# A change to a kernel

A Trainium2 kernel in raw Bass. Each change is traced through the code before it is run; then its result is given, and at the end why.

## The inputs

From the reference program:

~~~python
kernel_name = 'mk_audio_tower_d1_tok_audfeat512_r4_428c8b'
~~~

The reference program's inputs, by name, type and shape:

~~~text
x: float32 [16, 512, 128]
L0_tok_W0: float32 [128, 1024]
L0_tok_b0: float32 [128]
L0_tok_pos0: float32 [1, 127, 128]
L0_tok_W1: float32 [128, 2048]
L0_tok_b1: float32 [128]
L0_tok_pos1: float32 [1, 63, 128]
L0_tok_W2: float32 [128, 4096]
L0_tok_b2: float32 [128]
L0_tok_pos2: float32 [1, 31, 128]
L0_tok_scale_emb: float32 [3, 128]
L0_attn_w_qkv: float32 [384, 128]
L0_attn_w_agg: float32 [128, 128]
L0_attn_b_agg: float32 [128]
L0_ffn_expert_weights: float32 [1024, 2]
L0_ffn_expert_indices: int32 [1024, 2]
L0_ffn_w1: float32 [8, 128, 512]
L0_ffn_w2: float32 [8, 512, 128]
~~~

## The kernel

This version passes the check below. Parts that the changes do not touch are left out, as marked.

~~~python
from contextlib import ExitStack
import concourse.bass as bass
from concourse import mybir
F32 = mybir.dt.float32
F32R = mybir.dt.float32r
I32 = mybir.dt.int32
U32 = mybir.dt.uint32
ALU = mybir.AluOpType
ACT = mybir.ActivationFunctionType
AX_X = mybir.AxisListType.X
P = 128
BATCH, CTX = 16, 512
# ... lines 13 to 15 left out
N = sum(N_SCALE)
N0, N1 = P, N - P
TILE_N = (N0, N1)
NE = N + 1
NB = -(-N // 32)
TAPS = sum(PATCHES)
# ... lines 22 to 24 left out
HEADS, DH = 8, 16
HALF = HEADS // 2
EPS = 1e-5
PHASES = 4
T_FFN, TOP_K, EXPERTS, FFN = 1024, 2, 8, 512
FC = FFN // P
N_TILES = T_FFN * TOP_K // P + EXPERTS - 1
FFN_B = -(-T_FFN // N)
FJ = 2 * FFN_B
COLS = FJ * TOP_K
def ffn_rows(b, t):
    return max(0, min(TILE_N[t], T_FFN - N * b - P * t))
FFN_TILES = [(b, t) for b in range(FFN_B) for t in range(2) if ffn_rows(b, t)]
def table(b, t):
    return FFN_B * t + b
ROW = 132
ID, WEIGHT = P, P + 1
SPANS = (((0, N0),), ((0, 80), (80, N1)))
E0 = 7
ROUND_TILES = (3, 3, 3, 3, 3, 3, 3, 2)
ROUNDS = len(ROUND_TILES)
ROUND = max(ROUND_TILES)
TILES_BEFORE = [sum(ROUND_TILES[:n]) for n in range(ROUNDS + 1)]
assert TILES_BEFORE[-1] == N_TILES
WT_PARTS = ((0, 4), (4, 8), (8, 16), (16, 24), (24, 32), (32, 40), (40, 48), (48, 56))
X_SUBS = (2, 2)
X_PARTS = (tuple((0, 0, ph, ph + 1) for ph in range(PHASES))
           + tuple((g, sub, ph, ph + 2) for g, sub in ((0, 1), (1, 0), (1, 1)) for ph in (0, 2)))
def short(g, b0):
    return (0, g, ((0, 63, b0, 4), (63, 64, b0, 4))), (1, g, ((0, 63, b0, 4),))
UNITS = (*short(0, 0), (2, 0, ((0, 31, 0, 8),)), *short(0, 4), *short(1, 0), (2, 1, ((0, 31, 0, 8),)), *short(1, 4))
FIRST = 3
UNIT_AT = {0: 0, 1: 127, 2: 190}
# ... lines 58 to 65 stand in the diff
C_TILE = C_LT + 64
C_SGN = C_TILE + N_TILES * EXPERTS
C_LOW = C_SGN + 1
C_IDS = C_LOW + 1
C_SEL = C_IDS + COLS
C_UP = C_SEL + 2 * P
# ... lines 72 to 75 left out
def steps_of(u):
    scale, g, pieces = UNITS[u]
    if u == 0:
        return [(u, k, i, c) for k in range(3) for c in FIRST_TAPS for i in range(len(pieces))]
    return [(u, k, i, c) for i in range(len(pieces)) for k in range(3) for c in range(PATCHES[scale])]
LEFT = [s for u in range(FIRST, len(UNITS)) for s in steps_of(u)]
def unit_ends():
    ends, at = {}, 0
    for c in sorted(PLAN):
        for half in range(2):
            much = sum(PLAN[c][2:] if half else PLAN[c][:2])
            for s in LEFT[at:at + much]:
                if s == steps_of(s[0])[-1]:
                    assert s is LEFT[at + much - 1], (c, half, s)
                    ends[(c, half)] = s[0]
            at += much
    assert at == len(LEFT), (at, len(LEFT))
    return ends
UNIT_ENDS = unit_ends()
def units_for(b):
    return 1 + max(u for u, (scale, g, pieces) in enumerate(UNITS)
# ... lines 97 to 104 left out
def build(nc, x0, x1, wt, pos, bias, wqkv, wagg, bagg, consts, ew, ei, w1, w2, z0, out):
    with ExitStack() as ctx:
        def sb(name, shape, dt=F32):
            return ctx.enter_context(nc.sbuf_tensor(name, shape, dt))
        def sem(name):
            return ctx.enter_context(nc.semaphore(name))
# ... lines 111 to 129 left out
        q_hi = sb("q_hi", [P, 2, 2, NE], F32R)
        q_lo = sb("q_lo", [P, 2, 2, NE], F32R)
        k_a = sb("k_a", [P, 2, 2, NE], F32R)
        k_b = sb("k_b", [P, 2, 2, NE], F32R)
        v_aug = sb("v_aug", [P, 2, 2, HEADS, 32])
        nmax = sb("nmax", [P, 2, HALF, 32], F32R)
        probs = sb("probs", [P, 2, HALF, 2, NE])
# ... lines 137 to 143 left out
        idx_u = sb("idx_u", [P, N_TILES], U32)
# ... lines 145 to 153 left out
        te_f = sb("te_f", [P, N_TILES])
        te_i = sb("te_i", [P, N_TILES], I32)
        zero = sb("zero", [P, P])
        zs = sb("zs", [P, ROUND, ROW])
        slot_w = sb("slot_w", [P, N_TILES])
# ... lines 159 to 163 left out
        with nc.sbuf_tensor("counts", [P, 2, COLS, EXPERTS], F32) as counts, \
# ... lines 165 to 169 left out
                nc.sbuf_tensor("te_t", [P, N_TILES, EXPERTS], F32) as te_t:
            pass
        ahead = (ahead0, ahead1)
        h1k = sb("h1k", [P, FFN_B, 2, P])
# ... lines 174 to 190 left out
        w1_sb = sb("w1_sb", [P, EXPERTS, FFN])
        w2_sb = sb("w2_sb", [P, EXPERTS, FC, P])
        w1_now = sb("w1_now", [P, ROUND, FFN])
        w2_now = sb("w2_now", [P, ROUND, FC, P])
        hidT = sb("hidT", [P, ROUND, FC, P])
        zsT = sb("zsT", [P, ROUND, P])
        y_sb = sb("y_sb", [P, 2, ROUND, P])
        g_sb = sb("g_sb", [P, FJ, TOP_K, P])
        nmaxT = sb("nmaxT", [P, NE], F32R)
        sel_r = sb("sel_r", [P, 2, P], F32R)
# ... lines 201 to 206 stand in the diff
        y_dram = nc.dram_tensor("y_rows", (T_FFN * TOP_K + N_TILES * P, P), F32, kind="Internal").ap()
        ident = c_sb[:, C_IDENT:C_IDENT + P]
        consts_in, small_in = sem("consts_in"), sem("small_in")
        wqkv_in, agg_in = sem("wqkv_in"), sem("agg_in")
        idx_in, ew_in = sem("idx_in"), sem("ew_in")
# ... lines 212 to 215 left out
        pads_set, psum_set = sem("pads_set"), sem("psum_set")
# ... lines 217 to 231 left out
        s2_done, probs_ready = sem("s2_done"), sem("probs_ready")
        pv_done, o_raw_ready, o_tok_ready = sem("pv_done"), sem("o_raw_ready"), sem("o_tok_ready")
        rden_ready, o_ready, oT_ready = sem("rden_ready"), sem("o_ready"), sem("oT_ready")
        agg_done, h1_ready = sem("agg_done"), sem("h1_ready")
# ... lines 236 to 239 left out
        stats2_ready, mv2_ready = sem("stats2_ready"), sem("mv2_ready")
        eps2_added, rstd2_ready, z2_ready = sem("eps2_added"), sem("rstd2_ready"), sem("z2_ready")
        z2_twice, idx_ready, slot_w_ready = sem("z2_twice"), sem("idx_ready"), sem("slot_w_ready")
        y_in = [sem(f"y_in{t}") for t in range(2)]
        scattered = [sem(f"scattered{i}") for i in range(2)]
# ... lines 245 to 250 stand in the diff
        @block.sync
        def _(sp):
            def load_wt(n):
                lo, hi = WT_PARTS[n]
                sp.dma_start(w_raw[:, lo:hi], wt[:, lo:hi]).then_inc(wt_in[n], 16)
# ... lines 256 to 284 left out
            sp.dma_start(w1_sb[:], w1.rearrange("e h f -> h e f")).then_inc(w1_in, 16)
            sp.dma_start(w2_sb[:], w2.rearrange("e (c p) d -> p e c d", p=P)).then_inc(w2_in, 16)
            def store_h1(b):
                sp.wait_ge(h1_ready, b + 1)
# ... lines 289 to 291 left out
                sp.dma_start(out[b][N0:N, :], h1[0:N1, b % 2, 1, :]).then_inc(stored[b % 2], 16)
            def load_zs(n):
                if n:
                    sp.wait_ge(zs_turned, n)
                    sp.wait_ge(idx_ready, n)
                    sp.wait_ge(slot_w_ready, n)
                sp.dma_start(zs[:, 0:ROUND_TILES[n], :],
                             z_dram[TILES_BEFORE[n] * P:TILES_BEFORE[n + 1] * P, :].rearrange("(i p) d -> p i d", p=P)
                             ).then_inc(zs_in, 16)
            def load_y():
                for i in range(2):
# ... lines 303 to 309 stand in the diff
                        sp.dma_start(g[lo:hi, 0:FFN_B - 1],
                                     y[0:whole].rearrange("(b n) d -> n b d", n=N)[P * t + lo:P * t + hi]
                                     ).then_inc(y_in[t], 16)
                    sp.dma_start(g[0:last, FFN_B - 1],
                                 y[whole + P * t:whole + P * t + last]).then_inc(y_in[t], 16)
            for c in range(BATCH + 1):
# ... lines 316 to 319 left out
                    load_zs(0)
                if n == 0:
                    load_zs(1)
                if 0 <= n < ROUNDS - 2:
                    load_zs(n + 2)
# ... lines 325 to 331 stand in the diff
                                         h1k[lo:hi, :, t, :]).then_inc(final_out, 16)
                if c > FFN_B:
                    store_h1(c - 1)
            sp.wait_ge(final_out, 16 * sum(len(spans) for spans in SPANS))
            for i in range(2):
                sp.wait_ge(stored[i], 32 * len([b for b in range(FFN_B, BATCH) if b % 2 == i]))
        @block.gpsimd
        def _(pool):
# ... lines 340 to 343 left out
            for part in (q_hi, q_lo, k_a, k_b):
                g.memset(part[:, :, :, N:NE].bitcast(F32), 0.0)
# ... lines 346 to 351 left out
            def stage1(b):
# ... lines 353 to 355 left out
                g.tensor_tensor(var_eps[:], mv[:, :, 1], eps_t[:], ALU.add).then_inc(eps_added, 1)
                pool.wait_ge(eps_added, b + 1)
                g.tensor_tensor(rstd[:], var_eps[:], mhalf_t[:], ALU.pow).then_inc(rstd_ready, 1)
            def keep_h(b):
                pool.wait_ge(z_ready, b * 2 + 2)
                if b > 3:
                    pool.wait_ge(h1_ready, b - 3)
                g.tensor_tensor(hb[:, b % 4], h_sb[:], bagg_sb[:].unsqueeze(1).to_broadcast([P, 2, P]),
                                ALU.add).then_inc(hb_ready, 1)
            def ffn_rstd(b):
                pool.wait_ge(mv2_ready, 2 * b + 2)
                g.tensor_tensor(var_eps2[:], mv2[:, :, 1], eps_t[:], ALU.add).then_inc(eps2_added, 1)
# ... lines 368 to 382 left out
            def scatter(b, t, k):
                n, col = ffn_rows(b, t), table(b, t) * TOP_K + k
                g.indirect_dma_start(
                    z_dram, bass.IndirectOffsetOnAxis(ap=slot_u[0:n, col:col + 1], axis=0),
                    z2[0:n, b % 2, t, k, :], None).then_inc(scattered[b % 2], 16)
            def first_scores(b, blk):
                pool.wait_ge(s1_done, 2 * b + blk + 1)
            def second_scores(b, blk):
                pool.wait_ge(s2_done, 2 * b + blk + 1)
# ... lines 392 to 399 stand in the diff
                                     y_sb[:, n % 2, i, :], None).then_inc(y_out[n % 2], 16)
            def fetch_w1(n, lo, hi):
                if not 0 <= n < ROUNDS:
                    return
                for i in range(lo, min(hi, ROUND_TILES[n])):
                    e = pool.value_load(te_i[0:1, TILES_BEFORE[n] + i:TILES_BEFORE[n] + i + 1],
                                        min_val=0, max_val=EXPERTS - 1)
                    if n:
                        pool.wait_ge(hid_done, TILES_BEFORE[n - 1] + i + 1)
                    g.tensor_copy(w1_now[:, i, :],
                                  w1_sb[:, bass.ds(e, 1), :].rearrange("p a f -> p (a f)")).then_inc(w1_ready, 1)
            def fetch_w2(n):
                if not 0 <= n < ROUNDS:
                    return
                for i in range(ROUND_TILES[n]):
                    e = pool.value_load(te_i[0:1, TILES_BEFORE[n] + i:TILES_BEFORE[n] + i + 1],
                                        min_val=0, max_val=EXPERTS - 1)
                    if n:
# ... lines 418 to 430 stand in the diff
                    pool.wait_ge(w1_in, 16)
                    pool.wait_ge(tok_done, len(UNITS))
                    fetch_w1(0, 0, ROUND)
                paced = c < BATCH - 1
                if 0 <= b - 1 < FFN_B - 1:
# ... lines 436 to 440 left out
                if 0 <= b < FFN_B:
# ... lines 442 to 448 left out
                    if b == FFN_B - 1:
                        scatter(b, 1, 0)
                if 0 < n <= ROUNDS and paced:
# ... lines 452 to 455 left out
                if 0 < n <= ROUNDS and paced:
# ... lines 457 to 460 left out
                if b == FFN_B - 1:
# ... lines 462 to 465 left out
                if n >= 0:
                    fetch_w1(n + 1, 2, ROUND)
                if 0 < n <= ROUNDS and paced:
                    second_scores(c, 1)
                scatter_y(n - 1, 2)
                if 0 <= b < FFN_B - 1:
                    second_scores(c, 1)
# ... lines 473 to 480 stand in the diff
            def h_copy(b):
                act.wait_ge(h_turned, b + 1)
                if b:
                    act.wait_ge(hb_ready, b)
                    act.wait_ge(z_ready, 2 * b)
# ... lines 486 to 493 left out
            def k_high(b):
                act.wait_ge(k_done, b + 1)
                s.activation(k_a[:, b % 2, :, 0:N], m_ps[:, 1, 0:2 * N].rearrange("p (u n) -> p u n", u=2),
                             ACT.Copy, scale=c_sb[:, C_SGN:C_SGN + 1]).then_inc(k_hi_ready, 1)
            def exps(b, blk):
                n = TILE_N[blk]
                act.wait_ge(s2_done, 2 * b + blk + 1)
                for f in range(2):
                    s.activation(probs[0:n, blk, 2 * f:2 * f + 2].rearrange("p t u n -> p t (u n)"),
                                 s_ps[0:n, 2 * f:2 * f + 2, 0:2 * NE], ACT.Exp,
                                 scale=DH ** -0.5).then_inc(probs_ready, 1)
            def half_nmaxT_copy(b):
                act.wait_ge(max_placed, b + 1)
                s.copy(nmaxT[0:64], e_ps[0:64, 0:NE]).then_inc(max_half, 1)
            def o_raw_copy(b):
                act.wait_ge(pv_done, b + 1)
                if b:
                    act.wait_ge(o_tok_ready, b)
                s.copy(o_raw[:].rearrange("p r j i -> p r (j i)")[:, :, 0:N],
                       m_ps[:, 0, 0:2 * N].rearrange("p (r n) -> p r n", r=2)).then_inc(o_raw_ready, 1)
            def last_v_copy(b):
# ... lines 515 to 525 stand in the diff
                    return
                act.wait_ge(hid_done, TILES_BEFORE[n] + i + 1)
                s.activation(hidT[:, i].rearrange("p c s -> p (c s)"), e_ps[:] if i % 2 else m_ps[:, 1, :],
                             ACT.Gelu).then_inc(hidT_ready, 1)
            def load_table(func):
                s.activation(warm[func][:], c_sb[:, C_SGN:C_SGN + 1], func)
            def hi_w(n):
                lo, hi = WT_PARTS[n]
                act.wait_ge(wt_in[n], 16)
                s.copy(w_hi[:, lo:hi], w_raw[:, lo:hi]).then_inc(w_hi_ready, 1)
# ... lines 536 to 543 left out
            for m in range(2):
                lo, hi = WT_PARTS[m]
                s.dma_start(w_raw[:, lo:hi], wt[:, lo:hi]).then_inc(wt_in[m], 16)
# ... lines 547 to 560 left out
            counts_copy()
            act.wait_ge(consts_in, 16)
            load_table(ACT.Exp)
            act.wait_ge(pads_set, 1)
            for c in range(-2, BATCH):
                n = c - E0
# ... lines 567 to 573 stand in the diff
                    zT_copy(c + 1)
                if n == 0:
                    o_raw_copy(c - 1)
                if experts:
                    load_table(ACT.Gelu)
                gelu(n, 0)
                if c - 1 >= 0 and n != 0:
                    o_raw_copy(c - 1)
# ... lines 582 to 593 left out
                    hi_x(6)
                    hi_x(7)
                if c == 0:
                    hi_x(8)
                    hi_x(9)
                if 0 <= c < BATCH:
# ... lines 600 to 609 stand in the diff
        def _(dve):
            v = nc.vector
            v.memset(m_ps[:], 0.0).then_inc(psum_set, 1)
            def hT_evac(u):
                scale, g, pieces = UNITS[u]
                bank = s_ps[:, u] if u < FIRST else e_ps
                dve.wait_ge(tok_done, u + 1)
                at = 0
                for i, (first, n, b0, nb) in enumerate(pieces):
                    a = UNIT_AT[scale] + first
                    size = GROUP // X_SUBS[g]
                    subs = max(1, nb // size)
                    ps = bank[:, at:at + n * nb].rearrange("p (s n b) -> p s b n", s=subs, n=n)
                    at += n * nb
                    ins = v.tensor_tensor(
                        hT[:, g, b0:b0 + nb, a:a + n].rearrange("p (s b) n -> p s b n", s=subs), ps,
                        comb[:, a:a + n].unsqueeze(1).unsqueeze(1).to_broadcast([P, subs, nb // subs, n]),
                        ALU.add)
                ins.then_inc(hT_ready, 1)
            def lo_w(n):
                lo, hi = WT_PARTS[n]
                dve.wait_ge(w_hi_ready, n + 1)
                v.tensor_tensor(w_lo[:, lo:hi], w_raw[:, lo:hi], w_hi[:, lo:hi].bitcast(F32),
# ... lines 633 to 646 left out
            def prepare_comb():
                dve.wait_ge(small_in, 32)
                for i in range(3):
                    cs = comb[:, N_AT[i]:N_AT[i] + N_SCALE[i]]
                    v.tensor_scalar(cs, cs, bias_sb[:, i:i + 1], bias_sb[:, 3 + i:4 + i], ALU.add,
                                    ALU.add).then_inc(comb_ready, 1)
# ... lines 653 to 661 left out
            def route_ahead():
                dve.wait_ge(counts_ready, 1)
                link(v.tensor_copy(ahead[0][:, 16:], counts[:, 0]))
                at = 0
                for d in (1, 2, 4, 8, 16):
                    link(v.tensor_tensor(ahead[1 - at][:, 16:], ahead[at][:, 16:],
                                         ahead[at][:, 16 - d:16 + COLS - d], ALU.add))
                    at = 1 - at
            def route_tiles():
# ... lines 671 to 673 left out
                link(v.tensor_reduce(tiles_e[:], cmp_t[:], AX_X, ALU.add))
                link(v.tensor_tensor(lt_t[:], tiles_e[:].unsqueeze(1).to_broadcast([P, EXPERTS, EXPERTS]),
                                     c_sb[:, C_LT:C_LT + 64].rearrange("p (e f) -> p e f", f=EXPERTS), ALU.mult))
                link(v.tensor_reduce(base_e[:], lt_t[:], AX_X, ALU.add))
                link(v.tensor_tensor(end_e[:], base_e[:], tiles_e[:], ALU.add))
                link(v.tensor_scalar(base_s[:], base_e[:], float(P), None, ALU.mult))
            def route_slots():
                link(v.tensor_tensor(rank[:], ahead[1][:, 15:15 + COLS, :], counts[:, 1], ALU.add))
                link(v.tensor_tensor(rank[:], rank[:], base_s[:].unsqueeze(1).to_broadcast([P, COLS, EXPERTS]), ALU.add))
                v.tensor_tensor(te_t[:], end_e[:].unsqueeze(1).to_broadcast([P, N_TILES, EXPERTS]),
                                c_sb[:, C_TILE:C_TILE + N_TILES * EXPERTS].rearrange("p (i e) -> p i e", e=EXPERTS),
                                ALU.is_le)
                link(v.tensor_tensor(rank[:], rank[:], onehot[:], ALU.mult))
                v.tensor_reduce(te_f[:], te_t[:], AX_X, ALU.add)
                link(v.tensor_reduce(slot_f[:], rank[:], AX_X, ALU.add))
# ... lines 689 to 706 left out
            def k_unit(b):
                dve.wait_ge(k_hi_ready, b + 1)
                unit = c_sb[:, C_SEL:C_UP].rearrange("p (u n) -> p u n", u=2)[:, :, 0:1]
                v.scalar_tensor_tensor(out=k_b[:, b % 2, :, 0:N], in0=k_a[:, b % 2, :, 0:N].bitcast(F32),
                                       scalar=c_sb[:, C_UP:C_UP + 1], in1=unit.to_broadcast([P, 2, N]),
                                       op0=ALU.mult, op1=ALU.add).then_inc(k_b_ready, 1)
            def k_low(b):
                dve.wait_ge(k_hi_ready, b + 1)
                v.scalar_tensor_tensor(out=k_a[:, b % 2, :, 0:N],
                                       in0=m_ps[:, 1, 0:2 * N].rearrange("p (u n) -> p u n", u=2),
                                       scalar=c_sb[:, C_LOW:C_LOW + 1], in1=k_a[:, b % 2, :, 0:N].bitcast(F32),
                                       op0=ALU.mult, op1=ALU.add).then_inc(k_ready, 1)
# ... lines 719 to 724 left out
            def maxima(b, blk):
                n = TILE_N[blk]
                dve.wait_ge(s1_done, 2 * b + blk + 1)
                for f in range(2):
                    src = s_ps[0:n, 2 * f:2 * f + 2, 0:2 * NE].rearrange("p t (u n) -> p t u n", u=2)[:, :, :, 0:N]
                    v.tensor_reduce(nmax[0:n, blk, 2 * f:2 * f + 2, DH:DH + 2], src, AX_X, ALU.max,
                                    negate=True).then_inc(max_ready, 1)
            def last_maxima(b):
                for i, (banks, f, blk) in enumerate(zip(FIRSTS, (0, 0, 1, 1), (0, 1, 0, 1))):
                    n = TILE_N[blk]
                    dve.wait_ge(s1_done, 2 * b + i + 1)
                    src = pair_of(banks)[0:n, :, 0:2 * NE].rearrange("p t (u n) -> p t u n", u=2)[:, :, :, 0:N]
                    v.tensor_reduce(nmax[0:n, blk, 2 * f:2 * f + 2, DH:DH + 2], src, AX_X, ALU.max,
                                    negate=True).then_inc(max_ready, 1)
            def take_max(b):
                dve.wait_ge(max_placed, b + 1)
                v.scalar_tensor_tensor(out=q_lo[:, b % 2, :, 0:N], in0=q_lo[:, b % 2, :, 0:N].bitcast(F32),
                                       scalar=c_sb[:, C_UP:C_UP + 1],
                                       in1=m_ps[:, 2, 0:N].unsqueeze(1).to_broadcast([P, 2, N]),
                                       op0=ALU.mult, op1=ALU.add).then_inc(max_in, 1)
            def nmaxT_copy(b):
                dve.wait_ge(max_placed, b + 2)
                v.tensor_copy(nmaxT[64:P], e_ps[64:P, 0:NE]).then_inc(nmaxT_ready, 1)
# ... lines 748 to 761 left out
            def residual(b):
                dve.wait_ge(agg_done, b + 1)
                dve.wait_ge(hb_ready, b + 1)
                if b < FFN_B:
                    dst = h1k[:, b]
                else:
                    dst = h1[:, b % 2]
                    if b - 2 >= FFN_B:
                        dve.wait_ge(stored[b % 2], 32 * ((b - FFN_B) // 2))
                src = e_ps[:, 2 * P:4 * P] if b == BATCH - 2 else m_ps[:, 2, 0:2 * P]
# ... lines 772 to 778 stand in the diff
                    dve.wait_ge(pv_done, b + 1 + r)
                    v.transpose(o_tok[:, r].rearrange("p j i -> p (j i)"), m_ps[:, r, 0:32 * NB]).then_inc(o_tok_ready, 1)
                    dve.wait_ge(o_tok_ready, b + 1 + r)
                    v.reciprocal(rden[:, r], o_tok[:, r, :, DH]).then_inc(rden_ready, 1)
                    dve.wait_ge(rden_ready, b + 1 + r)
# ... lines 784 to 788 left out
            def last_residual(b):
                dve.wait_ge(stored[b % 2], 32 * ((b - FFN_B) // 2))
                for t in range(2):
                    n = TILE_N[t]
                    dve.wait_ge(agg_done, b + 1 + t)
                    v.tensor_tensor(h1[0:n, b % 2, t, :], s_ps[0:n, t, 0:P], hb[0:n, b % 4, t, :],
                                    ALU.add).then_inc(h1_ready, 1)
            def ffn_stats(b):
                dve.wait_ge(h1_ready, b + 1)
                for t in range(2):
                    v.bn_stats(stats2[:, t, :], h1k[:, b, t, :]).then_inc(stats2_ready, 1)
                dve.wait_ge(stats2_ready, 2 * b + 2)
                for t in range(2):
                    v.bn_aggr(mv2[:, t, :], stats2[:, t, :]).then_inc(mv2_ready, 1)
            def ffn_z(b):
                dve.wait_ge(rstd2_ready, b + 1)
                if b >= 2:
                    dve.wait_ge(scattered[b % 2], 16 * TOP_K * 2 * (b // 2))
# ... lines 807 to 817 stand in the diff
                m = ROUND_TILES[n]
                dve.wait_ge(zs_turned, n + 1)
                v.tensor_copy(zsT[:, 0:m, :].rearrange("p i s -> p (i s)"), e_ps[:, 0:m * P]).then_inc(zsT_ready, 1)
                v.tensor_copy(slot_w[:, TILES_BEFORE[n]:TILES_BEFORE[n + 1]], zs[:, 0:m, WEIGHT]).then_inc(slot_w_ready, 1)
                v.tensor_copy(idx_u[:, TILES_BEFORE[n]:TILES_BEFORE[n + 1]], zs[:, 0:m, ID]).then_inc(idx_ready, 1)
            def y_evac(n):
                if not 0 <= n < ROUNDS:
                    return
                m = ROUND_TILES[n]
                dve.wait_ge(y_done, n + 1)
                if n >= 2:
                    dve.wait_ge(y_out[n % 2], 16 * sum(ROUND_TILES[n % 2:n:2]))
                dve.wait_ge(slot_w_ready, n + 1)
                v.tensor_tensor(y_sb[:, n % 2, 0:m, :], e_ps[:, 0:m * P].rearrange("p (i d) -> p i d", i=m),
                                slot_w[:, TILES_BEFORE[n]:TILES_BEFORE[n + 1]].unsqueeze(2).to_broadcast([P, m, P]),
                                ALU.mult).then_inc(y_ready, 1)
# ... lines 834 to 854 left out
            for c in range(-2, BATCH + 1):
# ... lines 856 to 858 left out
                if n < ROUNDS:
                    y_evac(n - 1)
                if c == BATCH - 1:
                    last_maxima(c)
                elif 0 <= c < BATCH:
# ... lines 864 to 866 left out
                    lo_x(7)
                if 0 <= c - 2 < FFN_B:
                    ffn_z(c - 2)
                if n == 0:
                    zsT_evac(0)
# ... lines 872 to 878 stand in the diff
                    nmaxT_copy(c)
                elif c >= 0:
                    take_max(c)
                if c - 1 >= 0:
                    turn(c - 1)
# ... lines 884 to 905 left out
                if n == 2:
                    v.tensor_copy(sel_r[:].rearrange("p u n -> p (u n)"), c_sb[:, C_SEL:C_UP]).then_inc(consts_r, 1)
                if 0 < c + 1 < BATCH - 1:
                    v_copy(c + 1)
                if c == 1:
# ... lines 911 to 923 stand in the diff
        def _(pe):
            def tok(u, k, i, c):
                scale, g, pieces = UNITS[u]
                part = [n for n, (lo, hi) in enumerate(WT_PARTS) if lo == TAP_AT[scale] + c]
                if part and k == 0:
# ... lines 929 to 932 left out
                st, t = PATCHES[scale] // 2, TAP_AT[scale] + c
# ... lines 934 to 938 left out
                at = sum(piece_cols(p) for p in pieces[:i])
                bank = s_ps[:, u] if u < FIRST else e_ps
                ms = slice(m0, m0 + (n - 1) * step + 1, step)
                if subs == 1:
                    dst = bank[:, at:at + n * nb].rearrange("p (n b) -> p n b", n=n)
                    src = x_part[:, s0, c % PHASES, ms, :]
                else:
                    dst = bank[:, at:at + n * nb].rearrange("p (s n b) -> p s n b", s=subs, n=n)
                    src = x_part[:, s0:s0 + subs, c % PHASES, ms, :]
                at_piece = [s for s in steps_of(u) if u == 0 or s[2] == i]
                mm = pe.matmul(dst, w_part[:, t, :], src,
                               start=((u, k, i, c) == at_piece[0]), stop=((u, k, i, c) == at_piece[-1]))
                if (u, k, i, c) == steps_of(u)[-1]:
                    mm.then_inc(tok_done, 1)
            def tok_waits(u, k, i, c):
                scale, g, pieces = UNITS[u]
                taps = (c,) if u == 0 else range(PATCHES[scale])
# ... lines 956 to 959 left out
                elif k == 1:
# ... lines 961 to 973 left out
            def h_turn(b):
# ... lines 975 to 978 left out
                if 0 <= n < ROUNDS:
                    pe.wait_ge(hidT_ready, TILES_BEFORE[n] + (ROUND_TILES[n] - 1) // 2 * 2 + 1)
                h = hT[:, b // GROUP, b % GROUP]
                pe.transpose(m_ps[:, 1, 0:P], h[:, 0:N0], ident)
                pe.transpose(m_ps[0:N1, 1, P:2 * P], h[:, N0:N], ident).then_inc(h_turned, 1)
            def z_turn(b):
                pe.wait_ge(z_ready, b * 2 + 2)
                if b >= 3:
                    pe.wait_ge(h1_ready, b - 2)
                pe.transpose(m_ps[:, 2, 0:N0], z_sb[:, 0, :], ident)
                pe.transpose(m_ps[:, 2, N0:N], z_sb[0:N1, 1, :], ident[0:N1, 0:N1]).then_inc(z_turned, 1)
            def project_q(b):
# ... lines 991 to 993 left out
                elif b == 1:
                    pe.wait_ge(v_ready, 1)
                for u in range(2):
                    mm = pe.matmul(m_ps[:, 0, u * N:(u + 1) * N], wqkv_sb[:, u, :], zT[:], start=True, stop=True)
                mm.then_inc(q_done, 1)
            def project_k(b):
                if b + 1 < BATCH:
                    pe.wait_ge(h_ready, b + 2)
                else:
                    pe.wait_ge(hidT_ready, N_TILES - 1)
                for u in range(2):
                    mm = pe.matmul(m_ps[:, 1, u * N:(u + 1) * N], wqkv_sb[:, 2 + u, :], zT[:], start=True, stop=True)
                mm.then_inc(k_done, 1)
            def project_v(b):
                pe.wait_ge(q_ready, b + 1)
                pe.matmul(m_ps[:, 0, 0:P], zT[:, 0:N0], wqkv_sb[:, 4, :], start=True, stop=True)
                pe.matmul(m_ps[0:N1, 0, P:2 * P], zT[:, N0:N], wqkv_sb[:, 4, :], start=True,
                          stop=True).then_inc(v_done, 1)
            def four(dst, a, b, blk, u, start, stop, heads=range(HALF), rows=32):
                n = TILE_N[blk]
                for i, t in enumerate(heads):
                    rs = slice(32 * t, 32 * t + rows)
                    mm = pe.matmul(dst[0:n, i, u * NE:(u + 1) * NE], a[rs, u, P * blk:P * blk + n],
                                   b[rs, u, :], start=start, stop=stop)
                return mm
            def s1(b, blk):
                if blk == 0:
# ... lines 1021 to 1023 left out
                    if b:
                        pe.wait_ge(probs_ready, 4 * b)
# ... lines 1026 to 1030 left out
                for u in range(2):
                    four(s_ps, q_hi[:, b % 2], k_a[:, b % 2], blk, u, True, False)
                    mm = four(s_ps, q_lo[:, b % 2], k_b[:, b % 2], blk, u, False, True, rows=DH)
                mm.then_inc(s1_done, 1)
            def s1_pair(b, i):
                f, blk = divmod(i, 2)
                if i == 0:
                    pe.wait_ge(q_ready, b + 1)
                    pe.wait_ge(k_ready, b + 1)
# ... lines 1040 to 1048 stand in the diff
                for u in range(2):
                    four(dst, q_hi[:, b % 2], k_a[:, b % 2], blk, u, True, False, heads)
                    mm = four(dst, q_lo[:, b % 2], k_b[:, b % 2], blk, u, False, True, heads, DH)
                mm.then_inc(s1_done, 1)
# ... lines 1053 to 1059 stand in the diff
                    mm = pe.matmul(e_ps[64 * f:64 * f + 64, P * blk:P * blk + w],
                                   nmax[0:n, blk, 2 * f:2 * f + 2].rearrange("p t r -> p (t r)").bitcast(F32),
                                   ident[0:n, 0:w], start=True, stop=True)
                mm.then_inc(max_placed, 1)
            def s2_pair_products(b, i):
                f, blk = divmod(i, 2)
# ... lines 1066 to 1072 stand in the diff
                    four(dst, k_b[:, b % 2], q_lo[:, b % 2], blk, u, False, False, heads, DH)
            def s2_pair_maxima(b, i):
                f, blk = divmod(i, 2)
                n, dst = TILE_N[blk], pair_of(SECOND[i])
                if f:
                    pe.wait_ge(nmaxT_ready, 1)
                else:
                    pe.wait_ge(max_half, 1)
                pe.wait_ge(consts_r, 2)
                for u in range(2):
                    for t in range(2):
                        rs = slice(32 * (2 * f + t), 32 * (2 * f + t) + 32)
                        mm = pe.matmul(dst[0:n, t, u * NE:(u + 1) * NE], sel_r[rs, u, 0:n], nmaxT[rs, :],
                                       start=False, stop=(u == 1))
                mm.then_inc(s2_done, 1)
            def place_max(b):
                pe.wait_ge(max_ready, b * 4 + 4)
                pe.wait_ge(zT_ready, b + 2)
                for blk in range(2):
                    n = TILE_N[blk]
                    w = P if blk == 0 else NE - P
                    mm = pe.matmul(m_ps[:, 2, P * blk:P * blk + w], nmax[0:n, blk].rearrange("p t r -> p (t r)"),
                                   ident_r[0:n, 0:w], start=True, stop=True)
                mm.then_inc(max_placed, 1)
            def s2(b, blk):
                if blk == 0:
                    pe.wait_ge(max_ready, 4 * b + 4)
                else:
                    pe.wait_ge(probs_ready, 4 * b + 2)
# ... lines 1102 to 1104 left out
                for u in range(2):
                    mm = four(s_ps, k_b[:, b % 2], q_lo[:, b % 2], blk, u, False, u == 1)
                mm.then_inc(s2_done, 1)
            def pv(b, rs=range(2)):
                pe.wait_ge(probs_ready, b * 4 + 4)
                pe.wait_ge(v_ready, b + 2)
                for r in rs:
                    for blk in range(2):
                        n = TILE_N[blk]
                        for t in range(HALF):
                            mm = pe.matmul(m_ps[32 * t:32 * t + 32, 0, r * N:(r + 1) * N],
                                           v_aug[0:n, b % 2, blk, HALF * r + t, :],
                                           probs[0:n, blk, t, r, 0:N], start=(blk == 0), stop=(blk == 1))
                if rs[-1] == 1:
                    mm.then_inc(pv_done, 1)
            def last_pv(b, blk):
                pe.wait_ge(probs_ready, b * 4 + 3 + blk)
                if blk == 0:
                    pe.wait_ge(v_ready, b + 1)
                    pe.wait_ge(pads_set, 3)
                n = TILE_N[blk]
# ... lines 1126 to 1132 stand in the diff
                pe.wait_ge(oT_ready, b + 1)
                if b + 1 < BATCH - 1:
                    pe.wait_ge(max_in, b + 2)
                    bank = m_ps[:, 2, 0:2 * P]
                else:
                    pe.wait_ge(max_half, 1)
                    pe.wait_ge(nmaxT_ready, 1)
                    bank = e_ps[:, 2 * P:4 * P]
                pe.matmul(bank[:, 0:P], o_T[:, 0:N0], wagg_sb[:], start=True, stop=True)
                pe.matmul(bank[0:N1, P:2 * P], o_T[:, N0:N], wagg_sb[:], start=True, stop=True).then_inc(agg_done, 1)
            def last_aggregate(b):
                pe.wait_ge(oT_ready, b + 1)
                pe.wait_ge(probs_ready, 4 * b + 4)
                pe.matmul(s_ps[:, 0, 0:P], o_T[:, 0:N0], wagg_sb[:], start=True, stop=True).then_inc(agg_done, 1)
                pe.matmul(s_ps[0:N1, 1, 0:P], o_T[:, N0:N], wagg_sb[:], start=True, stop=True).then_inc(agg_done, 1)
            def zs_turn(n):
                if not 0 <= n < ROUNDS:
                    return
                pe.wait_ge(zs_in, 16 * (n + 1))
                if n:
                    pe.wait_ge(hidT_ready, TILES_BEFORE[n - 1] + 2)
# ... lines 1154 to 1156 left out
                for i in range(ROUND_TILES[n]):
                    mm = pe.transpose(e_ps[:, i * P:(i + 1) * P], zs[:, i, 0:P], ident)
                mm.then_inc(zs_turned, 1)
            def hidden(n, i):
                if not (0 <= n < ROUNDS and i < ROUND_TILES[n]):
                    return
                pe.wait_ge(zsT_ready, n + 1)
                pe.wait_ge(w1_ready, TILES_BEFORE[n] + i + 1)
                if i == 0:
                    pe.wait_ge(k_ready, min(E0 + n + 1, BATCH))
                elif i == 1:
                    if n:
                        pe.wait_ge(y_ready, n)
                else:
                    pe.wait_ge(hidT_ready, TILES_BEFORE[n] + i - 1)
                for c in range(FC):
                    mm = pe.matmul((e_ps if i % 2 else m_ps[:, 1])[:, c * P:(c + 1) * P],
                                   w1_now[:, i, c * P:(c + 1) * P], zsT[:, i, :], start=True, stop=True)
                mm.then_inc(hid_done, 1)
            def down(n, lo, hi):
                if not 0 <= n < ROUNDS:
                    return
                for i in range(lo, min(hi, ROUND_TILES[n])):
                    pe.wait_ge(w2_ready, TILES_BEFORE[n] + i + 1)
# ... lines 1181 to 1191 stand in the diff
                pe.matmul(e_ps[:, 0:P], zero[:], zero[:], start=True, stop=True)
            for u in range(FIRST):
                for s in steps_of(u):
                    if s[3] == 0 or u == 0:
                        tok_waits(*s)
                        if u == 2 and s[1:3] == (2, 0):
# ... lines 1198 to 1200 left out
                            for i, at in enumerate((C_ONES, C_TRI)):
                                pe.matmul(s_ps[:, 3, i * cols:(i + 1) * cols], c_sb[:, at:at + P], oh,
                                          start=True, stop=True).then_inc(counted, 1)
                    tok(*s)
            pe.wait_ge(consts_r, 1)
            pe.wait_ge(psum_set, 1)
            pe.wait_ge(wqkv_in, 16)
            pe.wait_ge(agg_in, 32)
# ... lines 1209 to 1221 stand in the diff
                s2_pair_products(b, 2)
# ... lines 1223 to 1230 stand in the diff
            for c in range(-2, BATCH):
                if c == BATCH - 1:
                    last_cycle(c)
                    continue
                n = c - E0
# ... lines 1236 to 1262 left out
                if n >= 0:
                    zs_turn(n + 1)
                tok_some(pm)
                if here:
                    s2(c, 0)
# ... lines 1268 to 1282 stand in the diff
    c[:, C_IDENT:C_IDENT + P] = np.eye(P)
    c[:, C_TRI:C_TRI + P] = np.triu(np.ones((P, P)), 1)
    c[:, C_ONES:C_ONES + P] = 1.0
    c[:, C_IOTA:C_IOTA + COLS * EXPERTS] = np.tile(np.arange(EXPERTS), COLS)
    c[:, C_THR:C_THR + P] = np.tile(np.arange(16) * P, EXPERTS)
    c[:, C_LT:C_LT + 64] = np.tril(np.ones((EXPERTS, EXPERTS)), -1).reshape(-1)
    c[:, C_TILE:C_TILE + N_TILES * EXPERTS] = np.repeat(np.arange(N_TILES), EXPERTS)
# ... lines 1290 to 1297 left out
    for t in range(HALF):
# ... lines 1299 to 1301 left out
def by_table(np, a, rest):
    out = np.full((P, FJ, TOP_K), rest, a.dtype)
    for b, t in FFN_TILES:
        n, at = ffn_rows(b, t), N * b + P * t
        out[0:n, table(b, t)] = a[at:at + n]
    return out
def free_slots(np):
    rows = np.zeros((N_TILES * P, ROW), np.float32)
    rows[:, ID] = T_FFN * TOP_K + np.arange(N_TILES * P)
    return rows
def kernel(**inputs):
# ... lines 1313 to 1318 left out
    twice = np.repeat(qkv[:, 0:2].reshape(P, 2, 2, HALF, 1, DH), 2, axis=4).reshape(P, 4, P)
    arrays = {
# ... lines 1321 to 1328 left out
        "wagg": a["L0_attn_w_agg"].T.reshape(2, HALF, DH, P).transpose(1, 0, 2, 3).reshape(P, P),
# ... lines 1330 to 1344 left out
~~~

## The check

Each version is built for the chip and then run in the instruction-level simulator with its race detector on. The run must end, and the outputs must be finite and agree with the reference within bounds. A version can fail by a data race, a semaphore race, a deadlock, NaN or inf, wrong values, a read of memory that it has not written, or a refusal by the build. The simulator fills memory that was never written with NaN and refuses most reads of bytes that still belong to an earlier tile.

## Change 1, to the kernel above

~~~diff
--- before.py
+++ after.py
@@ -58,8 +58,8 @@
 PLAN = {-2: (6, 22, 0, 0, 0), -1: (4, 8, 0, 2, 6), 0: (18, 8, 0, 10, 12), 1: (4, 10, 4, 10, 20), 2: (4, 10, 4, 10, 20),
         3: (4, 10, 4, 10, 20), 4: (4, 10, 4, 10, 20), 5: (4, 10, 4, 10, 20), 6: (4, 10, 4, 10, 20)}
 LAST_ZEROS = 6
-FIRSTS = (0, 1, 2, 0)
-SECOND = (1, 2, 0, 1)
+FIRSTS = (0, 2, 1, 0)
+SECOND = (2, 1, 0, 1)
 C_IDENT, C_TRI, C_ONES, C_IOTA = 0, P, 2 * P, 3 * P
 C_THR = C_IOTA + COLS * EXPERTS
 C_LT = C_THR + P
@@ -201,6 +201,8 @@
         s_ps = ctx.enter_context(nc.psum_tensor("s_ps", [P, 4, 512], F32))
         m_ps = ctx.enter_context(nc.psum_tensor("m_ps", [P, 3, 512], F32))
         e_ps = ctx.enter_context(nc.psum_tensor("e_ps", [P, 512], F32))
+        last_probs = w1_sb[:].rearrange("p e f -> p (e f)")[:, 0:2 * HALF * 2 * NE].rearrange(
+            "p (b t u n) -> p b t u n", b=2, t=HALF, u=2)
         def pair_of(banks):
             return m_ps[:, 1:3] if banks == 2 else s_ps[:, 2 * banks:2 * banks + 2]
         z_dram = nc.dram_tensor("z_slots", (N_TILES * P, ROW), F32, kind="Internal").ap()
@@ -245,6 +247,7 @@
         zs_in, zs_turned, zsT_ready = sem("zs_in"), sem("zs_turned"), sem("zsT_ready")
         w1_ready, w2_ready, hid_done, hidT_ready = sem("w1_ready"), sem("w2_ready"), sem("hid_done"), sem("hidT_ready")
         y_done, y_ready = sem("y_done"), sem("y_ready")
+        y_last_done, y_last = sem("y_last_done"), sem("y_last")
         y_out = [sem(f"y_out{i}") for i in range(2)]
         combined, final_out = [sem(f"combined{t}") for t in range(2)], sem("final_out")
         block = ctx.enter_context(nc.Block())
@@ -303,7 +306,7 @@
                     sp.wait_ge(y_out[i], 16 * sum(ROUND_TILES[i::2]))
                 y = y_dram[0:T_FFN * TOP_K].rearrange("(n k) d -> n (k d)", k=TOP_K)
                 whole = (FFN_B - 1) * N
-                for t in range(2):
+                for t in (1, 0):
                     last = ffn_rows(FFN_B - 1, t)
                     g = g_sb[:, FFN_B * t:FFN_B * (t + 1)].rearrange("p b k d -> p b (k d)")
                     for lo, hi in SPANS[t]:
@@ -325,7 +328,7 @@
                 if c == BATCH - 1:
                     load_y()
                 if c == BATCH:
-                    for t in range(2):
+                    for t in (1, 0):
                         sp.wait_ge(combined[t], (2, 4)[t])
                         for lo, hi in SPANS[t]:
                             sp.dma_start(out[0:FFN_B].rearrange("b n d -> n b d")[P * t + lo:P * t + hi],
@@ -392,8 +395,11 @@
             def scatter_y(n, i):
                 if not (0 <= n < ROUNDS and i < ROUND_TILES[n]):
                     return
+                if n == ROUNDS - 1:
+                    pool.wait_ge(y_last, i + 1)
+                elif i == 0:
+                    pool.wait_ge(y_ready, n + 1)
                 if i == 0:
-                    pool.wait_ge(y_ready, n + 1)
                     pool.wait_ge(idx_ready, n + 1)
                 at = TILES_BEFORE[n] + i
                 g.indirect_dma_start(y_dram, bass.IndirectOffsetOnAxis(ap=idx_u[:, at:at + 1], axis=0),
@@ -418,13 +424,6 @@
                         pool.wait_ge(y_done, n)
                     g.tensor_copy(w2_now[:, i].rearrange("p c d -> p (c d)"),
                                   w2_sb[:, bass.ds(e, 1), :, :].rearrange("p a c d -> p (a c d)")).then_inc(w2_ready, 1)
-            def combine(k):
-                pool.wait_ge(y_in[1], 16 * (len(SPANS[1]) + 1))
-                if k:
-                    pool.wait_ge(combined[1], 2)
-                for n, lo, hi in ((N1, 0, FFN_B - 1), (ffn_rows(FFN_B - 1, 1), FFN_B - 1, FFN_B)):
-                    g.tensor_tensor(h1k[0:n, lo:hi, 1, :], h1k[0:n, lo:hi, 1, :],
-                                    g_sb[0:n, FFN_B + lo:FFN_B + hi, k, :], ALU.add).then_inc(combined[1], 1)
             for c in range(-2, BATCH):
                 n, b = c - E0, c - 2
                 if n == 0:
@@ -473,8 +472,6 @@
                     scatter(b, 1, 0)
                 if 0 <= c - 1 < FFN_B:
                     ffn_rstd(c - 1)
-            combine(0)
-            combine(1)
         @block.scalar
         def _(act):
             s = nc.scalar
@@ -515,11 +512,22 @@
                 act.wait_ge(v_done, b + 1)
                 s.copy(v_aug[:, b % 2, :, :, 0:DH],
                        m_ps[:, 0, 0:2 * P].rearrange("p (t h d) -> p t h d", t=2, h=HEADS)).then_inc(v_ready, 1)
+            def last_y(i):
+                n, at = ROUNDS - 1, TILES_BEFORE[ROUNDS - 1] + i
+                act.wait_ge(y_last_done, i + 1)
+                if i == 0:
+                    act.wait_ge(y_out[n % 2], 16 * sum(ROUND_TILES[n % 2:n:2]))
+                    act.wait_ge(slot_w_ready, n + 1)
+                s.activation(y_sb[:, n % 2, i, :], e_ps[:, i * P:(i + 1) * P], ACT.Copy,
+                             scale=slot_w[:, at:at + 1]).then_inc(y_last, 1)
             def last_exps(b):
+                act.wait_ge(w1_ready, N_TILES)
                 for i, (banks, f, blk) in enumerate(zip(SECOND, (0, 0, 1, 1), (0, 1, 0, 1))):
                     n = TILE_N[blk]
+                    if i == 2:
+                        o_raw_copy(b - 1)
                     act.wait_ge(s2_done, 2 * b + i + 1)
-                    s.activation(probs[0:n, blk, 2 * f:2 * f + 2].rearrange("p t u n -> p t (u n)"),
+                    s.activation(last_probs[0:n, blk, 2 * f:2 * f + 2].rearrange("p t u n -> p t (u n)"),
                                  pair_of(banks)[0:n, :, 0:2 * NE], ACT.Exp, scale=DH ** -0.5).then_inc(probs_ready, 1)
             def gelu(n, i):
                 if not (0 <= n < ROUNDS and i < ROUND_TILES[n]):
@@ -567,7 +575,6 @@
                 experts = 0 <= n < ROUNDS
                 if c == BATCH - 1:
                     half_nmaxT_copy(c)
-                    o_raw_copy(c - 1)
                     last_exps(c)
                     continue
                 if 0 <= c + 1 < BATCH:
@@ -600,10 +607,13 @@
                     exps(c, 0)
                 if 0 <= c + 1 < BATCH:
                     k_high(c + 1)
+                if n == ROUNDS - 1:
+                    last_y(0)
                 if 0 <= c < BATCH:
                     exps(c, 1)
-                if c == BATCH - 2:
+                if n == ROUNDS - 1:
                     last_v_copy(c + 1)
+                    last_y(1)
             act.wait_ge(h1_ready, BATCH + 1)
             s.dma_start(out[BATCH - 1][N0:N, :], h1[0:N1, (BATCH - 1) % 2, 1, :]).then_inc(stored[(BATCH - 1) % 2], 16)
         @block.vector
@@ -772,7 +782,7 @@
                 v.tensor_tensor(dst, src.rearrange("p (t d) -> p t d", t=2), hb[:, b % 4], ALU.add).then_inc(h1_ready, 1)
             def last_pads(b):
                 dve.wait_ge(o_raw_ready, b)
-                dve.wait_ge(probs_ready, 4 * b + 2)
+                dve.wait_ge(probs_ready, 4 * b + 1)
                 v.memset(m_ps[:, 0:2, N:32 * NB], 1.0).then_inc(pads_set, 1)
             def last_norm(b):
                 for r in range(2):
@@ -807,11 +817,17 @@
                 for t in range(2):
                     v.tensor_scalar(z2[:, b % 2, t, 0, 0:P], h1k[:, b, t, :], mv2[:, t, 0:1], rstd2[:, t:t + 1],
                                     ALU.subtract, ALU.mult).then_inc(z2_ready, 1)
-            def combine(k):
-                dve.wait_ge(y_in[0], 16 * (len(SPANS[0]) + 1))
+            def combine(t, k):
+                dve.wait_ge(y_in[t], 16 * (len(SPANS[t]) + 1))
                 if k:
-                    dve.wait_ge(combined[0], 1)
-                v.tensor_tensor(h1k[:, :, 0, :], h1k[:, :, 0, :], g_sb[:, 0:FFN_B, k, :], ALU.add).then_inc(combined[0], 1)
+                    dve.wait_ge(combined[t], (1, 2)[t])
+                g = g_sb[:, FFN_B * t:FFN_B * (t + 1)]
+                if t == 0:
+                    v.tensor_tensor(h1k[:, :, 0, :], h1k[:, :, 0, :], g[:, :, k, :], ALU.add).then_inc(combined[0], 1)
+                else:
+                    for n, lo, hi in ((N1, 0, FFN_B - 1), (ffn_rows(FFN_B - 1, 1), FFN_B - 1, FFN_B)):
+                        v.tensor_tensor(h1k[0:n, lo:hi, 1, :], h1k[0:n, lo:hi, 1, :], g[0:n, lo:hi, k, :],
+                                        ALU.add).then_inc(combined[1], 1)
             def zsT_evac(n):
                 if not 0 <= n < ROUNDS:
                     return
@@ -872,7 +888,11 @@
                 if 0 <= c < BATCH - 1:
                     maxima(c, 1)
                 if c == BATCH:
+                    combine(1, 0)
+                    combine(1, 1)
                     last_norm(c - 1)
+                    combine(0, 0)
+                    combine(0, 1)
                     last_residual(c - 1)
                     continue
                 if c == BATCH - 1:
@@ -911,13 +931,8 @@
                     lo_x(8)
                 if c == 2:
                     lo_x(9)
-                if c == BATCH - 1:
-                    combine(0)
-                    combine(1)
                 if c - 1 >= 0:
                     residual(c - 1)
-                if n == ROUNDS - 1:
-                    y_evac(n)
                 if 0 <= c - 1 < FFN_B:
                     ffn_stats(c - 1)
         @block.tensor
@@ -1040,9 +1055,9 @@
                     pe.wait_ge(k_b_ready, b + 1)
                     pe.wait_ge(probs_ready, 4 * b - 1)
                 elif i == 1:
+                    pe.wait_ge(h1_ready, b - 1)
+                elif i == 2:
                     pe.wait_ge(probs_ready, 4 * b)
-                elif i == 2:
-                    pe.wait_ge(h1_ready, b - 1)
                 else:
                     pe.wait_ge(max_ready, 4 * b + 1)
                 heads, dst = range(2 * f, 2 * f + 2), pair_of(FIRSTS[i])
@@ -1053,7 +1068,7 @@
             def place_pair(b, f):
                 pe.wait_ge(max_ready, 4 * b + 2 + 2 * f)
                 if f == 0:
-                    pe.wait_ge(y_ready, ROUNDS)
+                    pe.wait_ge(y_last, ROUND_TILES[-1])
                 for blk in range(2):
                     n = TILE_N[blk]
                     w = P if blk == 0 else NE - P
@@ -1066,7 +1081,7 @@
                 if i < 3:
                     pe.wait_ge(max_ready, 4 * b + 2 + i)
                 else:
-                    pe.wait_ge(probs_ready, 4 * b + 1)
+                    pe.wait_ge(probs_ready, 4 * b + 2)
                 heads, dst = range(2 * f, 2 * f + 2), pair_of(SECOND[i])
                 for u in range(2):
                     four(dst, k_a[:, b % 2], q_hi[:, b % 2], blk, u, u == 0, False, heads)
@@ -1126,7 +1141,7 @@
                 for r in range(2):
                     for t in range(HALF):
                         mm = pe.matmul(m_ps[32 * t:32 * t + 32, r, 0:N], v_aug[0:n, b % 2, blk, HALF * r + t, :],
-                                       probs[0:n, blk, t, r, 0:N], start=(blk == 0), stop=(blk == 1))
+                                       last_probs[0:n, blk, t, r, 0:N], start=(blk == 0), stop=(blk == 1))
                     if blk:
                         mm.then_inc(pv_done, 1)
             def aggregate(b):
@@ -1181,11 +1196,15 @@
                     if i == 0:
                         pe.wait_ge(hidT_ready, TILES_BEFORE[n + 1])
                         pe.wait_ge(zsT_ready, min(n + 2, ROUNDS))
+                    elif n == ROUNDS - 1:
+                        pe.wait_ge(y_last, i)
                     for c in range(FC):
                         mm = pe.matmul(e_ps[:, i * P:(i + 1) * P], hidT[:, i, c, :],
                                        w2_now[:, i, c, :],
                                        start=(c == 0), stop=(c == FC - 1))
-                    if i == ROUND_TILES[n] - 1:
+                    if n == ROUNDS - 1:
+                        mm.then_inc(y_last_done, 1)
+                    elif i == ROUND_TILES[n] - 1:
                         mm.then_inc(y_done, 1)
             pe.wait_ge(zero_set, 1)
             for _ in range(10):
@@ -1209,13 +1228,14 @@
             def last_cycle(b):
                 s1_pair(b, 0)
                 s1_pair(b, 1)
+                down(ROUNDS - 1, 1, ROUND)
                 s1_pair(b, 2)
                 pv(b - 1, range(0, 1))
                 s1_pair(b, 3)
                 place_pair(b, 0)
                 s2_pair_products(b, 0)
+                s2_pair_maxima(b, 0)
                 pv(b - 1, range(1, 2))
-                s2_pair_maxima(b, 0)
                 s2_pair_products(b, 1)
                 s2_pair_maxima(b, 1)
                 place_pair(b, 1)
@@ -1223,8 +1243,8 @@
                 s2_pair_maxima(b, 2)
                 s2_pair_products(b, 3)
                 s2_pair_maxima(b, 3)
+                last_pv(b, 0)
                 aggregate(b - 1)
-                last_pv(b, 0)
                 last_pv(b, 1)
                 keep(LAST_ZEROS, probs_ready, 4 * b + 4)
                 last_aggregate(b)
@@ -1268,15 +1288,15 @@
                 if ahead1:
                     project_k(c + 1)
                 tok_some(p3)
-                ahead_of = 1 if n == ROUNDS - 1 else 2
-                down(n, 0, ahead_of)
+                down(n, 0, 1 if n == ROUNDS - 1 else 2)
                 if here:
                     s2(c, 1)
                 if behind:
                     aggregate(c - 1)
                 if ahead1:
                     project_v(c + 1)
-                down(n, ahead_of, ROUND)
+                if n < ROUNDS - 1:
+                    down(n, 2, ROUND)
                 tok_some(p4)
 def constants(np):
     c = np.zeros((P, C_END), np.float32)
~~~

### Trace

1. Hunks in order.
- FIRSTS becomes (0,2,1,0) and SECOND (2,1,0,1): bank pairs of the last cycle.
- `last_probs`: a view over `w1_sb`.
- New semaphores `y_last_done`, `y_last`.
- SP loads and stores FFN halves in order t = 1, 0.
- `scatter_y` of round 7 waits `y_last`.
- Pool's `combine` goes; DVE's takes (t, k).
- ACT: `last_y`, `last_exps` into `last_probs`, `o_raw_copy(b-1)` before i = 2, `last_y(0)` and `last_y(1)` in cycle 14.
- `last_pads` waits 4b+1, not 4b+2.
- DVE: `combine` moves to c = 16; `y_evac(7)` goes.
- PE: changed waits in `s1_pair`, `place_pair`, `s2_pair_products`; `last_pv` source; `down(7,1)` moves into `last_cycle`; `pv` r = 1 moves after `s2_pair_maxima(b, 0)`, and `last_pv(0)` before `aggregate`.

2. Sizes. UNIT_AT with the 31 columns of scale 2 gives N = 221, so N1 = 93, NE = 222, FFN_B = 5, N_TILES = 23. `last_probs` takes 2·4·2·222 = 3552 elements; `w1_sb` has 8·512 = 4096 per partition. It fits, with the same axes and dtype as `probs`.

3. Does any read of `w1_sb` remain when ACT overwrites it? Its printed readers are the 23 copies in `fetch_w1`, each with `.then_inc(w1_ready, 1)`. `last_exps` begins with `act.wait_ge(w1_ready, N_TILES)`. An instruction's increment comes on completion by all eight cores, so 23 means all reads ended. The load DMA came before through `w1_in`. `last_pv` reads rows 0:n and columns 0:N, all written by the Exp over 0:2·NE. Ordered.

4. First-score banks, b = 15. i = 0 writes `s_ps` 0:2 after probs_ready 59, when exps(14,1) f = 0 has read them. i = 1 writes `m_ps` 1:3. Bank 1 was last read by `k_low(15)`, covered by k_ready 16 in i = 0. Bank 2 was last read by `residual(13)`, and `h1_ready, b - 1` = 14 covers that; `aggregate(13)` itself waited for `max_in` 15. i = 2 writes `s_ps` 2:4 after probs_ready 60, the last Exp of cycle 14. i = 3 reuses `s_ps` 0:2 after max_ready 61, which is `last_maxima` i = 0 on FIRSTS[0] = 0. The four waits match the four banks.

5. Second-score banks. i = 0 into `m_ps` 1:3 waits max_ready 62, the reduce of FIRSTS[1] = 2. i = 1 into `s_ps` 2:4 waits 63, FIRSTS[2] = 1. i = 2 into `s_ps` 0:2 waits 64, FIRSTS[3] = 0. i = 3 into `s_ps` 2:4 waits probs_ready 62, the Exp of i = 1, and SECOND[1] = 1. All agree.

6. Is 4b+1 enough for `last_pads`? It writes columns 221:224 of `m_ps` banks 0 and 1. Of the Exps only that of i = 0 reads bank 1, probs_ready 61. Bank 0 is read by `o_raw_copy(14)`, and `o_raw_ready` 15 is awaited. PE next writes those banks in `last_pv(0)`, after `pads_set` 3. The other PE work then is on `s_ps` or `e_ps`. No bank is shared at once.

7. Does `o_raw_copy(14)` in the middle of `last_exps` close a loop? It needs pv_done 15, from `pv(b - 1, range(1, 2))`. PE reaches that after `s2_pair_maxima(b, 0)`, which needs `max_half` 1; ACT issues that copy before `last_exps`. The Exp of i = 0 and 1 need s2_done 31 and 32, neither needing `o_raw`. `nmaxT_copy` precedes `turn(14)` on DVE and needs max_placed 17, from `place_pair(b, 1)`, with no ACT wait later than `max_half`. No loop.

8. `last_pv(0)` now stands before `aggregate(14)`, and needs `pads_set` 3. DVE could deadlock if `last_pads` came after `residual(14)`, which waits agg_done 15. The call line is left out. The printed end of the loop, from `if n == 2` to `ffn_stats`, and the c == BATCH branch do not contain it, so it lies ahead of `residual`. Its own waits need probs_ready 61 and `o_raw_ready` 15, both met before `last_pv(0)`. The loop is open.

9. The later `aggregate(14)` reads `o_T`; can batch 15 overwrite it? `residual(14)` waits `agg_done` 15 on DVE before `last_norm(15)`. `aggregate` writes `e_ps` columns 256:512 after `max_half` and `nmaxT_ready`, so both copies out of `e_ps` are complete. The `last_pv` groups live in `m_ps` banks 0 and 1; a start in `e_ps` clears none of their bits. What `keep` writes is left out; in the earlier order too no printed wait stood between it and `residual(14)`.

10. Round 7 outputs. In cycle 14 PE runs `down(7,0,1)` with w2_ready 22, hidT_ready 23, zsT_ready 8, writes `e_ps[:, 0:128]` and raises `y_last_done` to 1. ACT's `last_y(0)` follows `k_high(15)`. It waits y_out[1] ≥ 16·9 = 144, from rounds 1, 3, 5, whose scatters Pool issues no later than n = 6, and `slot_w_ready` 8. Neither needs exps(14,1). The round-7 scatters cannot add to that count early, since they wait on `y_last`.

11. Bank conflict on `e_ps`: PE's `down(7,1)` writes columns 128:256 of the bank that `last_y(0)` reads. The line `pe.wait_ge(y_last, i)` with i = 1 separates them. `last_y(1)` waits `y_last_done` 2, and `place_pair(b, 0)` waits `y_last` 2. The Trainium skill's PSUM page makes disjoint columns of one bank collide too; these waits close that case.

12. Does ACT block PE here? ACT goes exps(14,1), `last_v_copy(15)`, `last_y(1)`. PE reaches `down(7,1)` after `s1_pair` 0 and 1, needing probs_ready 59 and h1_ready 14, plus earlier q and k counts. None depends on `last_y(1)`. Then ACT proceeds to `half_nmaxT_copy`. It moves.

13. The removed `y_evac(7)` took the eighth `y_ready` with it, and the eighth `y_done` goes as well. Printed users: `hidden` waits `y_ready, n` at most 7, `scatter_y` of the earlier rounds waits `y_ready, n + 1` at most 7, `place_pair` now waits `y_last`, `scatter_y(7)` likewise, `y_evac` waits `y_done, n + 1` at most 7, `fetch_w2` waits y_done n at most 7. No orphan among printed lines. `scatter_y(7)` keeps its `idx_ready` 8. ACT's Copy with a [P,1] fp32 scale from SBUF and a PSUM input is legal, as ACTIVATE takes per-partition scale operands.

14. `combine`. y_in[1] reaches 16·3 = 48 and y_in[0] 32, as awaited. t = 1: k = 0 adds 2 to `combined[1]`, k = 1 waits 2 and ends at 4; t = 0 waits 1, ends at 2. SP waits `(2, 4)[t]`. Last rows for t = 1: 1024 − 884 − 128 = 12, both loaded and used. DVE waiting for `y_in[1]` before `last_norm(15)` needs Pool's scatters and SP's `load_y`, which need `y_last` and earlier counts such as `idx_ready` 8. SP's stores for batch 13, which `last_residual` needs (stored[1] ≥ 160), are issued at c = 14, before `load_y`. No cycle.

15. `pv(14)` still reads the old `probs`, after probs_ready 60, and the last Exp no longer writes there. Its r = 1 start clears bits after r = 0 is complete, so no sum is lost.

16. Weighed: no fault found. The riskiest new access is ACT's write of `last_probs` over `w1_sb`, closed by `act.wait_ge(w1_ready, N_TILES)`; next is the two-step use of `e_ps`, closed by `pe.wait_ge(y_last, i)`. The remainder of doubt lies in the omitted lines, such as `keep` and the `last_pads` call. The forecast is a pass.

Verdict before the run: it passes the check (chance of passing: 84 in 100).

### Result

The version passed the check. It also gave the right result on a Trainium2 chip.

## Why change 1 passed

A near version failed with a data race:

~~~text
PsumBankConflict: PSUM bank conflict (core 0): DVE WRITE(m_ps) and the earlier PE WRITE(m_ps) both use PSUM bank 5, partitions 0-31, and nothing orders them: the earlier instruction is PE instruction #2296 and engine DVE is only synchronized with PE instructions through #2273.
Prior Instruction I-5491 :  PE Matmult out=[dt.float32@m_ps_set+734:[[1536, 93], [1, 222]]] in=[dt.float32r@nmaxT_set+14208:[[222, 32], [1, 222]], dt.float32r@sel_r_set+16512:[[256, 32], [1, 93]]] start_tensor_calc=False stop_tensor_calc=True tile_size=(32, 128) tile_position=(64, 0) 
[cut]
~~~

From that version to this one:

~~~diff
--- before.py
+++ after.py
@@ -60,5 +60,5 @@
 LAST_ZEROS = 6
 FIRSTS = (0, 2, 1, 0)
-SECOND = (2, 1, 0, 2)
+SECOND = (2, 1, 0, 1)
 C_IDENT, C_TRI, C_ONES, C_IOTA = 0, P, 2 * P, 3 * P
 C_THR = C_IOTA + COLS * EXPERTS
@@ -783,5 +783,5 @@
             def last_pads(b):
                 dve.wait_ge(o_raw_ready, b)
-                dve.wait_ge(probs_ready, 4 * b + 2)
+                dve.wait_ge(probs_ready, 4 * b + 1)
                 v.memset(m_ps[:, 0:2, N:32 * NB], 1.0).then_inc(pads_set, 1)
             def last_norm(b):
@@ -1082,5 +1082,5 @@
                     pe.wait_ge(max_ready, 4 * b + 2 + i)
                 else:
-                    pe.wait_ge(probs_ready, 4 * b + 1)
+                    pe.wait_ge(probs_ready, 4 * b + 2)
                 heads, dst = range(2 * f, 2 * f + 2), pair_of(SECOND[i])
                 for u in range(2):
~~~

The weakest place is `last_pads`, whose memset writes `m_ps[:, 0:2, N:32 * NB]`, so banks 0 and 1 of `m_ps`, while PE is still issuing second scores. Here `SECOND = (2, 1, 0, 1)` lets only i = 0 use `m_ps[:, 1:3]`. The Exp of i = 0 raises `probs_ready` to 61, and `dve.wait_ge(probs_ready, 4 * b + 1)` waits for that. Later pairs go to `s_ps`, and `last_pv` waits `pads_set` 3. Bank 0 is covered by `o_raw_ready` 15. The last pair reuses `s_ps` 2:4 behind `probs_ready` 62, the Exp of i = 1.

The near version had `SECOND = (2, 1, 0, 2)`, so i = 3 wrote `m_ps[:, 1:3]` again. Its message shows this: `m_ps_set+734` is 512 + 222, bank 1 of `m_ps` with u = 1; 93 rows mean blk 1; `nmaxT_set+14208` is 64·222, partition 64, so f = 1. That is i = 3. The memset waited for 62, which cannot cover i = 3, whose Exp gives 64. The message calls this bank 5: four of `s_ps`, then `m_ps`.

The deciding rule is the PSUM page's and the message's: two engines on one bank and quadrant must be ordered, whatever the columns.

The trace in hindsight. The forecast was right. Step 6 decided it: it listed what uses `m_ps` banks 0 and 1 around the memset and found the other PE work on `s_ps` or `e_ps`, which is what the near version broke. Step 5 gives the matching waits. The last step ranked `last_probs` as the riskiest access instead. The counts 59, 61, 62, 144, 160, 3552 and 12 all recount. Steps 8 and 9 rested partly on left-out lines, the `last_pads` call and `keep`; the pass settles that neither hangs nor races in the simulator, and the chip run gave the right values.

To carry over. When score pairs are moved to other PSUM banks, list every engine's reads and writes of each bank after the count that a fill of that bank waits for, and check that no later pair returns to it unless it is ordered with the fill, even at other columns.
